# A change to a kernel

A Trainium2 kernel in raw Bass. Each change is traced through the code before it is run; then its result is given, and at the end why.

## The inputs

From the reference program:

~~~python
kernel_name = 'mk_perceiver_d2_seqx_r8_c82c2b'
~~~

The reference program's inputs, by name, type and shape:

~~~text
x: float32 [128, 32, 128]
ctx_768: float32 [128, 257, 96]
L0_xattn_Wq: float32 [128, 1024]
L0_xattn_Wk: float32 [96, 1024]
L0_xattn_Wv: float32 [96, 1024]
L0_xattn_Wo: float32 [1024, 128]
L0_xattn_bo: float32 [128]
L0_attn_Wq: float32 [128, 16, 64]
L0_attn_Wk: float32 [128, 16, 64]
L0_attn_Wv: float32 [128, 16, 64]
L0_attn_Wo: float32 [16, 64, 128]
L0_attn_proj: float32 [64, 64]
L0_attn_W1: float32 [128, 512]
L0_attn_b1: float32 [512]
L0_attn_W2: float32 [512, 128]
L0_attn_b2: float32 [128]
L0_attn_ln1_g: float32 [128]
L0_attn_ln1_b: float32 [128]
L0_attn_ln2_g: float32 [128]
L0_attn_ln2_b: float32 [128]
L0_ffn_gate_w: float32 [8, 128]
L0_ffn_w1: float32 [8, 128, 128]
L0_ffn_b1: float32 [8, 128]
L0_ffn_w2: float32 [8, 128, 128]
L0_ffn_b2: float32 [8, 128]
L0_ffn_w3: float32 [8, 128, 128]
L0_ffn_b3: float32 [8, 128]
L0_ffn_sw1: float32 [256, 128]
L0_ffn_sw2: float32 [256, 128]
L0_ffn_sw3: float32 [128, 256]
L1_xattn_q_w: float32 [128, 128]
L1_xattn_q_b: float32 [128]
L1_xattn_kv_w: float32 [96, 256]
L1_xattn_kv_b: float32 [256]
L1_xattn_proj_w: float32 [128, 128]
L1_xattn_proj_b: float32 [128]
L1_attn_Wq: float32 [128, 128]
L1_attn_Wk: float32 [128, 128]
L1_attn_Wv: float32 [128, 128]
L1_attn_Wo: float32 [128, 128]
L1_attn_bo: float32 [128]
L1_ffn_gate_w: float32 [32, 128]
L1_ffn_expert_gate: float32 [32, 64, 128]
L1_ffn_expert_up: float32 [32, 64, 128]
L1_ffn_expert_down: float32 [32, 128, 64]
L1_ffn_shared_gate_w: float32 [64, 128]
L1_ffn_shared_up_w: float32 [64, 128]
L1_ffn_shared_down_w: float32 [128, 64]
~~~

## The kernel

This version passes the check below. Parts that the changes do not touch are left out, as marked.

~~~python
from contextlib import ExitStack
import numpy as np
import concourse.bass as bass
from concourse import mybir
F32 = mybir.dt.float32
F32R = mybir.dt.float32r
ACT = mybir.ActivationFunctionType
ALU = mybir.AluOpType
AX = mybir.AxisListType
B, N, D = 128, 32, 128
P = 128
T = B * N // P
SEQ = P // N
C, CA = 96, 97
NK = 257
H = 16
HG = 4
DH0 = 64
DH1 = D // H
EPS_LN = 1e-5
# ... lines 21 to 25 left out
def at(ap, t):
    return ap[:, bass.ds(t, 1), :].rearrange("p t n -> p (t n)")
class Chain:
    def __init__(self, eng, sem, per_tile):
        self.eng, self.sem, self.per, self.base, self.n = eng, sem, per_tile, 0, 0
    def tile(self, t):
        self.base, self.n = t * self.per, 0
    def done(self, ins):
        self.n += 1
        ins.then_inc(self.sem, 1)
        self.eng.wait_ge(self.sem, self.base + self.n)
    def end(self):
        assert self.n == self.per, (self.n, self.per)
# ... lines 39 to 41 left out
        sb = lambda n, s: ctx.enter_context(nc.sbuf_tensor(n, s, F32))
        self.x = sb("x", [P, T, D])
        self.stats = sb("stats", [P, T, 6])
        self.mean = sb("mean", [P, T])
# ... lines 46 to 48 left out
        self.rstd = sb("rstd", [P, T])
        self.ident = sb("ident", [P, P])
        self.sems = []
        self.ps = ctx.enter_context(nc.psum_tensor("ps", [P, 8, 512], F32))
    def sem(self, name):
        self.sems.append(self.nc.alloc_semaphore(name))
        return self.sems[-1]
# ... lines 56 to 59 left out
def add_to_x_and_count(nc, k, chain, t, psum, bias, xs=None):
    xt = at(k.x, t)
    chain.done(nc.vector.tensor_tensor(xt, psum, xt, ALU.add))
    chain.done(nc.vector.tensor_tensor(xt, xt, bias, ALU.add))
    nc.vector.nop(nofuse=True)
    return nc.vector.bn_stats(at(k.stats, t), xt)
def rstd_dve(nc, k, dve, ln, eps):
    col = lambda n: k.stats[:, :, n:n + 1].rearrange("p t o -> p (t o)")
    h = k.half
    nc.vector.tensor_tensor(h[:, 0, :], col(1), col(4), ALU.add)
    nc.vector.tensor_tensor(h[:, 1, :], col(1), col(4), ALU.subtract)
    nc.vector.tensor_tensor(h[:, 2, :], col(2), col(5), ALU.add).then_inc(ln, 1)
    dve.wait_ge(ln, 1)
    nc.vector.tensor_scalar(k.mean[:, :], h[:, 0, :], 0.5, None, ALU.mult)
    nc.vector.tensor_tensor(h[:, 3, :], h[:, 1, :], h[:, 1, :], ALU.mult)
    nc.vector.tensor_scalar(h[:, 4, :], h[:, 2, :], 1.0 / D, eps, ALU.mult, ALU.add).then_inc(ln, 1)
    dve.wait_ge(ln, 2)
    nc.vector.scalar_tensor_tensor(k.var_eps[:, :], h[:, 3, :], 0.25, h[:, 4, :], ALU.mult, ALU.add).then_inc(ln, 1)
    dve.wait_ge(ln, 4)
    nc.vector.reciprocal(k.rstd[:, :], k.std[:, :]).then_inc(ln, 1)
    dve.wait_ge(ln, 5)
# ... lines 81 to 83 left out
def normalise(nc, k, out, t):
    return nc.vector.tensor_scalar(out, at(k.x, t), k.mean[:, bass.ds(t, 1)], k.rstd[:, bass.ds(t, 1)],
                                   ALU.subtract, ALU.mult)
def split(nc, dve, hi, lo, src, count, n):
    nc.vector.tensor_copy(hi, src).then_inc(count, 1)
    dve.wait_ge(count, n + 1)
    return nc.vector.tensor_tensor(lo, src, hi.bitcast(F32), ALU.subtract)
# ... lines 91 to 94 left out
def stage_xattn(nc, k, name, w, ctx_t, ctx_k, ctx_l, last_mask, scratch, next_loads,
                x_dram=None, ident=None):
    first = name == "l0"
    with ExitStack() as ctx:
        sb = lambda n, s: ctx.enter_context(nc.sbuf_tensor(f"{name}_{n}", s, F32))
        sem = lambda n: k.sem(f"{name}_{n}")
# ... lines 101 to 103 left out
        bo = sb("bo", [P, D])
        W = sb("W", [B, H, D])
        w_in = sem("w_in")
        ps = k.ps
        with ExitStack() as prep:
            psb = lambda n, s: prep.enter_context(nc.sbuf_tensor(f"{name}_{n}", s, F32))
            psem = lambda n: k.sem(f"{name}_{n}")
            made = psem("made")
            moved = psem("moved")
# ... lines 113 to 122 left out
                hm, qb = psb("hm", [P, H]), psb("qb", [P, 1])
# ... lines 124 to 222 left out
        xn = sb("xn", [P, D])
        xnT = sb("xnT", [P, P])
# ... lines 225 to 227 left out
        den = sb("den", [P, 2, HG])
        rden = sb("rden", [P, 2, HG])
        pT = sb("pT", [P, 2, HG * P])
# ... lines 231 to 236 left out
        S_B, T_B, A_B, O_B = 0, 4, 6, 7
        ln, xn_ok, xt_mm, xt_sb = sem("ln"), sem("xn_ok"), sem("xt_mm"), sem("xt_sb")
        q_mm, q_sb, s_mm, nm_ok = sem("q_mm"), sem("q_sb"), sem("s_mm"), sem("nm_ok")
        exp_ok, norm_ok, t_mm = sem("exp_ok"), sem("norm_ok"), sem("t_mm")
        pt_a, pt_v, o_mm, o_sb = sem("pt_a"), sem("pt_v"), sem("o_mm"), sem("o_sb")
        out_mm, x_ok, steps, last_ok = sem("out_mm"), sem("x_ok"), sem("steps"), sem("last_ok")
# ... lines 243 to 246 left out
        def tiles(eng, tile):
            tile(0, 0, 1, first=True)
            with eng.Fori(0, (T - 4) // 2) as i:
                tile(2 * i + 1, 1, i + 2)
                tile(2 * i + 2, 0, i + 2)
            tile(T - 3, 1, T // 2)
            tile(T - 2, 0, T // 2, x_after=False)
            tile(T - 1, 1, None, x_after=False, last=True)
# ... lines 255 to 280 left out
        def _(pe):
# ... lines 282 to 289 left out
            def scores(b, j, after):
                for hg in range(HG):
                    if after is not None:
                        pe.wait_ge(exp_ok, 4 * after + hg + 1)
                    last_i = nc.tensor.matmul(ps[:, S_B + hg, 0:NK], q1[:, j, hg, b, :],
                                              ctxT[:, j, b * NK:b * NK + NK], start=True, stop=True)
                    if hg % 2:
                        last_i.then_inc(s_mm, 1)
# ... lines 298 to 361 left out
        def _(dve):
# ... lines 363 to 374 left out
            def divide(u, b):
                par = b % 2
                dve.wait_ge(exp_ok, 4 * u + 4)
                chain.done(nc.vector.reciprocal(rden[:, par, :], den[:, par, :]))
                nc.vector.tensor_tensor(last_p[:, HG * b:HG * b + HG], probs[:, par, :, NK - 1], rden[:, par, :],
                                        ALU.mult)
                for hg in range(HG):
                    pr = probs[:, par, hg, 0:NK - 1]
                    last_i = nc.vector.tensor_scalar(pr, pr, rden[:, par, hg:hg + 1], None, ALU.mult)
                last_i.then_inc(norm_ok, 1)
            def residual(t):
                dve.wait_ge(out_mm, t + 1)
                add_to_x_and_count(nc, k, chain, t, ps[:, A_B, 0:D], bo[:, :]).then_inc(x_ok, 1)
# ... lines 388 to 427 left out
        def _(act):
# ... lines 429 to 431 left out
            def exps(u, par):
                for hg in range(HG):
                    if hg % 2 == 0:
                        act.wait_ge(nm_ok, 2 * u + hg // 2 + 1)
                    nc.scalar.activation(probs[:, par, hg, :], ps[:, S_B + hg, 0:NK], ACT.Exp,
                                         bias=nmax[:, par, hg:hg + 1], accum_out=den[:, par, hg:hg + 1]
                                         ).then_inc(exp_ok, 1)
            def tile(t, j, fills, first=False, x_after=True, last=False):
                for b in range(SEQ):
                    u = 4 * t + b
                    if b < SEQ - 1 or not last:
                        exps(u + 1, (b + 1) % 2)
                    act.wait_ge(t_mm, u + 1)
                    nc.scalar.copy(pT[:, 0, :], ps[:, T_B, :]).then_inc(pt_a, 1)
                    act.wait_ge(o_mm, u + 1)
                    nc.scalar.copy(oT[:, j, :, b, :], ps[0:CA, O_B, :].rearrange("c (h n) -> c h n", h=H)
                                   ).then_inc(o_sb, 1)
                    if b == SEQ - 2 and x_after:
                        turned(t + 2)
# ... lines 451 to 459 left out
def performer_weights(nc, ctx, w):
    sizes = {"wqT": [P, H // 2, D], "wkT": [P, H // 2, D], "projT": [P, DH0], "wq": [P, H * DH0], "wk": [P, H * DH0],
# ... lines 462 to 466 left out
    bufs = {n: ctx.enter_context(nc.sbuf_tensor(f"enc_{n}", size, F32)) for n, size in sizes.items()}
    return bufs, [(bufs[n], w[n]) for n in sizes]
def stage_performer(nc, k, bufs):
    HALF = 8 * DH0
    dn = float(DH0) ** -0.25
    with ExitStack() as ctx:
        sb = lambda n, s: ctx.enter_context(nc.sbuf_tensor(f"enc_{n}", s, F32))
        ps = k.ps
# ... lines 475 to 478 left out
        with ExitStack() as att:
            sb = lambda n, s: att.enter_context(nc.sbuf_tensor(f"enc_{n}", s, F32))
            sem = lambda n: k.sem(f"enc_{n}")
            wq, wk, wv, wo, blocks, mask = [bufs[n] for n in ("wq", "wk", "wv", "wo", "blocks", "mask")]
# ... lines 483 to 486 left out
            with ExitStack() as prep:
                psb = lambda n, s: prep.enter_context(nc.sbuf_tensor(f"enc_{n}", s, F32))
# ... lines 489 to 495 left out
                made, moved, ln = psem("made"), psem("moved"), psem("ln_a")
                xn_ok, xt_mm, xt_sb = psem("xn_ok_a"), psem("xt_mm_a"), psem("xt_sb_a")
                d_mm, max_ok, steps, fin = psem("d_mm"), psem("max_ok"), psem("steps_a"), psem("fin")
                block = prep.enter_context(nc.Block())
                @block.tensor
                def _(pe):
# ... lines 502 to 509 left out
                    def turn(g, j):
                        pe.wait_ge(xn_ok, g + 1)
                        for n in range(4):
                            last = nc.tensor.transpose(ps[:, 4 + j, n * P:n * P + P], xn4[:, j, n, :], k.ident[:, :])
                        last.then_inc(xt_mm, 1)
# ... lines 515 to 539 left out
                def _(dve):
# ... lines 541 to 545 left out
                    def normal(g, j):
                        for n in range(4):
                            last = normalise(nc, k, xn4[:, j, n, :], 4 * g + n)
                        last.then_inc(xn_ok, 1)
# ... lines 550 to 587 left out
            xn, xr = sb("xn", [P, D]), sb("xr", [P, D])
            xnT = sb("xnT", [P, P])
# ... lines 590 to 594 left out
            va = sb("va", [P, H, DH0 + 1])
            sm = sb("sm", [P, 4, 512])
            at_sb, atT = sb("at", [P, 1024]), sb("atT", [P, 1024])
            diag, mx, cc = sb("diag", [P, H]), sb("mx", [P, H]), sb("cc", [P, H])
# ... lines 599 to 685 left out
            def _(pe):
# ... lines 687 to 690 left out
                def step(t, front=True, x_after=True):
# ... lines 692 to 710 left out
            def _(act):
# ... lines 712 to 730 left out
                def step(t, fr=True, x_after=True):
                    act.wait_ge(qt_mm, t + 1)
                    nc.scalar.activation(qfT[:, :], both(RA), ACT.Copy, bias=EPS_KERN).then_inc(qt_ok, 1)
                    if fr:
                        for part in range(4):
                            front(t + 1, part)
                    act.wait_ge(at_mm, t + 1)
                    nc.scalar.copy(atT[:, :], both(RB)).then_inc(atT_ok, 1)
                    if fr:
                        front(t + 1, 4)
                    if x_after:
                        x_next(t + 2)
# ... lines 743 to 751 left out
            def _(dve):
# ... lines 753 to 774 left out
                def divide(t, half):
                    dve.wait_ge(o_mm, 2 * t + half + 1)
                    pair = (RB, RA)[half]
                    for par in range(2):
                        src = ps[:, pair + par, 0:260].rearrange("p (n e) -> p n e", e=65)
# ... lines 780 to 782 left out
                    for par in range(2):
                        src = ps[:, pair + par, 0:260].rearrange("p (n e) -> p n e", e=65)
# ... lines 785 to 789 left out
                def residual(t):
                    normalise(nc, k, xr[:, :], t).then_inc(xr_ok, 1)
                    dve.wait_ge(xr_ok, t + 1)
                    dve.wait_ge(wo_mm, t + 1)
                    nc.vector.tensor_tensor(at(res, t), ps[:, RA, 0:D], xr[:, :], ALU.add).then_inc(res_ok, 1)
                    dve.wait_ge(res_ok, t + 2)
                    nc.vector.nop(nofuse=True)
                    nc.vector.bn_stats(at(k.stats, t), at(res, t))
# ... lines 798 to 800 left out
                def step(t, fr=True, x_after=True):
                    if fr:
                        parts(t + 1)
                    mask_s(t, 0)
                    mask_s(t, 1)
                    if fr:
                        front_q(t + 1)
                    if x_after:
                        dve.wait_ge(xt_mm, t + 2)
                        x_norm(t + 2)
                    divide(t, 0)
                    divide(t, 1)
                    residual(t)
# ... lines 814 to 830 left out
        with ExitStack() as net:
# ... lines 832 to 840 left out
            ln, n1, n2, o1_ok = sem("ln"), sem("n1"), sem("n2"), sem("o1_ok")
# ... lines 842 to 845 left out
            def _(pe):
                def turn(t, j):
                    pe.wait_ge(stage_ok, t + 1)
                    nc.tensor.transpose(ps[:, 0, 0:P], staged[:, j, :], k.ident[:, :]).then_inc(tr_mm, 1)
# ... lines 850 to 876 left out
            def _(dve):
# ... lines 878 to 894 left out
                def count(t):
                    dve.wait_ge(y_ok, t + 1)
                    nc.vector.nop(nofuse=True)
                    nc.vector.bn_stats(at(k.stats, t), at(res, t))
# ... lines 899 to 915 left out
            def _(act):
                rstd_act(nc, k, act, ln)
                def turn(t):
                    act.wait_ge(tr_mm, t + 1)
                    nc.scalar.copy(o1T[:, :], ps[:, 0, 0:P]).then_inc(tr_ok, 1)
                def expo(t, j):
                    act.wait_ge(z_ok, t + 1)
                    nc.scalar.activation(ez[:, :], z[:, j, :], ACT.Exp).then_inc(e_ok, 1)
# ... lines 924 to 961 left out
        with ExitStack() as end:
            sem = lambda n: k.sem(f"fin_{n}")
            centred = end.enter_context(nc.sbuf_tensor("fin_centred", [P, 2, D], F32))
            ln, sub, st = sem("ln"), sem("sub"), sem("st")
# ... lines 966 to 970 left out
            def _(dve):
# ... lines 972 to 975 left out
                def add(t, j):
# ... lines 977 to 979 left out
                def count(t):
                    dve.wait_ge(st, t + 1)
                    nc.vector.nop(nofuse=True)
                    nc.vector.bn_stats(at(k.stats, t), at(k.x, t))
# ... lines 984 to 994 left out
def ranked_mask(nc, dve, count, s, gt, eq, lower, mask, n, keep, base):
    shape = [P, T, n, n]
# ... lines 997 to 1008 left out
def router_logits(nc, k, ctx, name, gate, gate_in, n_experts, logits, sb, sem):
    xn, xnT = sb("xn_r", [P, 2, D]), sb("xnT_r", [P, 2, P])
    xn_ok, xt_mm, xt_sb, lg_mm = sem("xn_ok_r"), sem("xt_mm_r"), sem("xt_sb_r"), sem("lg_mm")
    ps = k.ps
# ... lines 1013 to 1035 left out
def stage_moe0(nc, k, w):
    ED = E0 * D
    with ExitStack() as ctx:
        sb = lambda n, s: ctx.enter_context(nc.sbuf_tensor(f"m0_{n}", s, F32))
        ps = k.ps
# ... lines 1041 to 1047 left out
        with ExitStack() as r:
            rsb = lambda n, s: r.enter_context(nc.sbuf_tensor(f"m0_{n}", s, F32))
            rsem = lambda n: k.sem(f"m0_{n}")
            gate, lower = rsb("gate", [P, E0]), rsb("lower", [P, E0, E0])
            lg, mx = rsb("lg", [P, T, E0]), rsb("mx", [P, T])
            gt, eq = rsb("gt", [P, T, E0, E0]), rsb("eq", [P, T, E0, E0])
            g_in, w_in, ln, st, ex = rsem("g_in"), rsem("w_in"), rsem("ln"), rsem("st"), rsem("ex")
# ... lines 1055 to 1097 left out
        with ExitStack() as m:
            sb = lambda n, s: m.enter_context(nc.sbuf_tensor(f"m0_{n}", s, F32))
            sem = lambda n: k.sem(f"m0_{n}")
            xn, xnT = sb("xn", [P, D]), sb("xnT", [P, P])
# ... lines 1102 to 1107 left out
            H1, X3, HT, UP, XT = 0, 2, 4, 6, 7
# ... lines 1109 to 1113 left out
            def _(pe):
                def turn(t):
                    pe.wait_ge(xn_ok, t + 1)
                    nc.tensor.transpose(ps[:, XT, 0:P], xn[:, :], k.ident[:, :]).then_inc(xt_mm, 1)
# ... lines 1118 to 1127 left out
                def step(t, nxt=True):
                    pe.wait_ge(x_ok, t + 1)
# ... lines 1130 to 1137 left out
                    if nxt:
                        pe.wait_ge(xt_sb, t + 2)
# ... lines 1140 to 1156 left out
                pe.wait_ge(xt_sb, 1)
# ... lines 1158 to 1164 left out
            def _(act):
                def turn(t):
                    act.wait_ge(xt_mm, t + 1)
                    nc.scalar.copy(xnT[:, :], ps[:, XT, 0:P]).then_inc(xt_sb, 1)
# ... lines 1169 to 1173 left out
                def step(t, nxt=True):
                    if nxt:
                        turn(t + 1)
                    act.wait_ge(ht_mm, t + 1)
                    nc.scalar.copy(hT[:, :], both(HT)).then_inc(ht_ok, 1)
                    if nxt:
                        silus(t + 1)
                turn(0)
                silus(0)
                with act.Fori(0, T - 1) as t:
                    step(t)
                step(T - 1, nxt=False)
            @block.vector
            def _(dve):
                dve.sem_inc(x_ok, 1)
                dve.sem_inc(y2_ok, 1)
                chain = Chain(dve, steps, 2)
                def weigh(t):
                    dve.wait_ge(h1_mm, t + 1)
                    nc.vector.tensor_tensor(ex(z[:, :]), ex(both(H1)), col(score, t), ALU.mult).then_inc(z_raw, 1)
                    dve.wait_ge(sa_ok, t + 1)
                    nc.vector.tensor_tensor(sh[:, :], ps[:, UP, 2 * P:4 * P], sa[:, :], ALU.mult).then_inc(sh_ok, 1)
                def step(t, nxt=True, nxt2=True):
                    chain.tile(t)
                    xt = at(k.x, t)
                    dve.wait_ge(zo_mm, t + 1)
                    nc.vector.tensor_tensor(xt, ps[:, XT, P:P + D], xt, ALU.add).then_inc(x_ok, 1)
                    dve.wait_ge(x3_mm, t + 1)
                    nc.vector.tensor_tensor(ex(g3[:, :]), ex(both(X3)), col(gain, t), ALU.mult).then_inc(g3_raw, 1)
                    if nxt:
                        weigh(t + 1)
                    if nxt2:
                        dve.wait_ge(xt_mm, t + 2)
                        normalise(nc, k, xn[:, :], t + 2).then_inc(xn_ok, 1)
                    dve.wait_ge(x2_mm, t + 1)
                    nc.vector.tensor_tensor(x2[:, :], both(HT), b2[:, :], ALU.add).then_inc(y2_ok, 1)
                    dve.wait_ge(y2_ok, t + 2)
                    dve.wait_ge(g3_ok, t + 1)
                    chain.done(nc.vector.tensor_tensor(x2[:, :], x2[:, :], g3[:, :], ALU.mult))
                    nc.vector.tensor_reduce(y[:, :], x2[:, :].rearrange("p (e d) -> p d e", e=E0), AX.X,
                                            ALU.add).then_inc(x2_ok, 1)
                    dve.wait_ge(x2_ok, t + 1)
                    chain.done(nc.vector.tensor_tensor(xt, xt, y[:, :], ALU.add))
                    nc.vector.nop(nofuse=True)
                    nc.vector.bn_stats(at(k.stats, t), xt)
                    chain.end()
                normalise(nc, k, xn[:, :], 0).then_inc(xn_ok, 1)
                weigh(0)
                dve.wait_ge(xt_mm, 1)
                normalise(nc, k, xn[:, :], 1).then_inc(xn_ok, 1)
                with dve.Fori(0, T - 2) as t:
                    step(t)
                step(T - 2, nxt2=False)
                step(T - 1, nxt=False, nxt2=False)
            @block.gpsimd
            def _(pool):
                def bias1(t):
                    pool.wait_ge(z_raw, t + 1)
                    nc.gpsimd.tensor_tensor(z[:, :], z[:, :], b1[:, :], ALU.add).then_inc(z_ok, 1)
                def step(t, nxt=True):
                    nc.gpsimd.tensor_tensor(ex(mb3[:, :]), ex(b3[:, :]), col(mask, t), ALU.mult).then_inc(mb3_ok, 1)
                    pool.wait_ge(mb3_ok, t + 1)
                    pool.wait_ge(g3_raw, t + 1)
                    nc.gpsimd.tensor_tensor(g3[:, :], g3[:, :], mb3[:, :], ALU.add).then_inc(g3_ok, 1)
                    pool.wait_ge(g3_ok, t + 1)
                    if nxt:
                        bias1(t + 1)
                bias1(0)
                with pool.Fori(0, T - 1) as t:
# ... lines 1243 to 1250 stand in the diff
    with ExitStack() as ctx:
# ... lines 1252 to 1448 stand in the diff
    NU = len(UNITS)
    COLS = (E1 + 1) * I1
    NPAIR = E1 // 2
    with ExitStack() as ctx:
        sb = lambda n, s: ctx.enter_context(nc.sbuf_tensor(f"m1_{n}", s, F32))
        ps = k.ps
        comb = sb("comb", [P, T, E1 + 1])
        wg, wu, wd = sb("wg", [P, COLS]), sb("wu", [P, COLS]), sb("wd", [P, NPAIR + 1, D])
        wide = ctx.enter_context(nc.sbuf_tensor("m1_wide", [P, 4, E1 * I1], F32R))
        loads = [(wg, w["wg"]), (wu, w["wu"]), (wd, w["wd"])]
        with ExitStack() as r:
            rsb = lambda n, s: r.enter_context(nc.sbuf_tensor(f"m1_{n}", s, F32))
# ... lines 1461 to 1468 left out
            g_in, w_in, ln, st, sg = rsem("g_in"), rsem("w_in"), rsem("ln"), rsem("st"), rsem("sg")
# ... lines 1470 to 1473 left out
            def _(sp):
                sp.dma_start(gate[:, :], w["gate"]).then_inc(g_in, 16)
                sp.dma_start(lower[:, :, :], w["lower"]).then_inc(g_in, 16)
                for dst, src in loads:
                    sp.dma_start(dst[:], src).then_inc(w_in, 16)
# ... lines 1479 to 1485 left out
            def _(act):
                rstd_act(nc, k, act, ln)
# ... lines 1488 to 1491 left out
            def _(dve):
                rstd_dve(nc, k, dve, ln, EPS_LN)
                vector(dve)
                dve.wait_ge(w_in, 16 * len(loads))
                for n, src in enumerate((wg, wu)):
                    split(nc, dve, wide[:, 2 * n, :], wide[:, 2 * n + 1, :], src[:, 0:E1 * I1], halves, n)
# ... lines 1498 to 1500 left out
                nc.vector.tensor_reduce(gs[:, :, :], four, AX.X, ALU.add).then_inc(st, 1)
                dve.wait_ge(st, 1)
                ranked_mask(nc, dve, st, gs, gt[:, :, :, :], eq[:, :, :, :], lower, gm[:, :, :], 8, 4, 1)
                nc.vector.tensor_tensor(four, four, gm[:, :, :, None].to_broadcast([P, T, 8, 4]), ALU.mult).then_inc(st, 1)
# ... lines 1505 to 1514 left out
                nc.vector.scalar_tensor_tensor(rest[:, :, :], rest[:, :, :], 0.0, sc[:, :, :], ALU.is_lt,
                                               ALU.mult).then_inc(st, 1)
                dve.wait_ge(st, 10)
                nc.vector.tensor_reduce(tot[:, :], rest[:, :, :], AX.X, ALU.add).then_inc(st, 1)
# ... lines 1519 to 1521 left out
                nc.vector.reciprocal(tot[:, :], tot[:, :]).then_inc(st, 1)
# ... lines 1523 to 1525 left out
        with ExitStack() as m:
            sb = lambda n, s: m.enter_context(nc.sbuf_tensor(f"m1_{n}", s, F32))
            sem = lambda n: k.sem(f"m1_{n}")
            xn, xnT = sb("xn", [P, D]), sb("xnT", [P, 2, P])
# ... lines 1530 to 1533 left out
            (xn_ok, xt_mm, xt_sb, gu_mm, sg_ok, hh_raw, hh_ok, tr_mm, tr_ok, dn_mm, out_mm, x_ok, steps) = [sem(n) for n in (
                "xn_ok xt_mm xt_sb gu_mm sg_ok hh_raw hh_ok tr_mm tr_ok dn_mm out_mm x_ok steps").split()]
            G_B, T_B, ACC, XT = 0, 4, 6, 7
            block = m.enter_context(nc.Block())
            @block.tensor
            def _(pe):
                def turn(t):
                    pe.wait_ge(xn_ok, t + 1)
                    nc.tensor.transpose(ps[:, XT, 0:P], xn[:, :], k.ident[:, :]).then_inc(xt_mm, 1)
# ... lines 1543 to 1599 left out
            def _(act):
                def turn(t, j):
                    act.wait_ge(xt_mm, t + 1)
                    nc.scalar.copy(xnT[:, j, :], ps[:, XT, 0:P]).then_inc(xt_sb, 1)
# ... lines 1604 to 1607 left out
                def moved(g, j, v):
                    par = (NU * j + g) % 2
                    p, n = (P, 512) if UNITS[g] > 1 else (I1, P)
                    act.wait_ge(tr_mm, v + 1)
                    nc.scalar.copy(hT[0:p, par, 0:n], ps[0:p, T_B + par, 0:n]).then_inc(tr_ok, 1)
                def tile(t, j, last=False):
                    for g in range(NU):
                        v = NU * t + g
                        if g < NU - 1:
                            silu(g + 1, j, v + 1)
                        elif not last:
                            silu(0, 1 - j, v + 1)
                        if g == 1 and not last:
                            turn(t + 1, 1 - j)
                        moved(g, j, v)
# ... lines 1623 to 1630 left out
            def _(dve):
                def weights(t, j):
                    nc.vector.tensor_scalar(comb_t[:, j, :], at(comb, t), 1.0, None, ALU.mult)
                def up(g, j, v):
                    par, n = (NU * j + g) % 2, UNITS[g] * I1
                    dve.wait_ge(sg_ok, v + 1)
                    nc.vector.tensor_tensor(hh[:, par, 0:n], ps[:, G_B + 2 * par + 1, 0:n], sg[:, par, 0:n],
                                            ALU.mult).then_inc(hh_raw, 1)
                def parts(t, j):
                    dve.wait_ge(xt_sb, t + 1)
                    split(nc, dve, xh[:, j, :], xl[:, j, :], xnT[:, j, :], xh_ok, t).then_inc(xs_ok, 1)
                def out(t):
                    dve.wait_ge(dn_mm, NU * t + NU)
                    nc.vector.tensor_tensor(at(k.x, t), ps[:, ACC, 0:D], at(k.x, t), ALU.add).then_inc(x_ok, 1)
                def tile(t, j, first=False, last=False, last2=False):
                    for g in range(NU):
# ... lines 1647 to 1657 left out
                        if g == 2 and not last and not last2:
                            dve.wait_ge(xt_mm, t + 2)
                            normalise(nc, k, xn[:, :], t + 2).then_inc(xn_ok, 1)
                normalise(nc, k, xn[:, :], 0).then_inc(xn_ok, 1)
# ... lines 1662 to 1664 left out
                dve.wait_ge(xt_mm, 1)
                normalise(nc, k, xn[:, :], 1).then_inc(xn_ok, 1)
# ... lines 1667 to 1675 left out
            def _(pool):
                def weigh(g, j, v):
# ... lines 1678 to 1680 left out
                    nc.gpsimd.tensor_tensor(h, h, comb_t[:, j, EG * g:EG * g + n, None].to_broadcast([P, n, I1]),
                                            ALU.mult).then_inc(hh_ok, 1)
# ... lines 1683 to 1694 left out
def program(nc, d, out, scratch):
    with ExitStack() as ctx:
        k = Core(nc, ctx)
        with ExitStack() as layer0:
            enc, enc_loads = performer_weights(nc, layer0, {n[2:]: a for n, a in d.items() if n.startswith("e_")})
            stage_xattn(nc, k, "l0", {n[3:]: a for n, a in d.items() if n.startswith("a0_")},
                        d["ctx_t"], d["ctx_k"], d["ctx_l"], d["last_mask"], scratch, enc_loads, d["x"], d["ident"])
# ... lines 1702 to 1711 left out
def layout(v):
    f = np.float32
    rows = lambda a, n=P: np.broadcast_to(np.asarray(a), (n, np.asarray(a).shape[-1]))
    x = np.asarray(v["x"]).reshape(B * N, D)
    c = np.asarray(v["ctx_768"])
    ca = np.concatenate([c, np.ones((B, NK, 1), f)], axis=2).reshape(T, SEQ, NK, CA)
# ... lines 1718 to 1720 left out
    last_mask = np.tile(np.repeat(np.eye(2 * SEQ, SEQ, dtype=f), HG, axis=0), (HG, 1))
    pad = lambda a: np.concatenate([a, np.zeros((a.shape[0], 1), f)], axis=1)
    two = lambda a: a.reshape(H // 2, P, a.shape[1]).transpose(1, 0, 2)
    d = {"x": x, "ident": np.eye(P, dtype=f), "ctx_t": ctx_t, "ctx_k": ctx_k, "ctx_l": ctx_l,
# ... lines 1725 to 1730 left out
    kv = np.concatenate([np.asarray(v["L1_xattn_kv_w"]), np.asarray(v["L1_xattn_kv_b"])[None]], axis=0).T
# ... lines 1732 to 1734 left out
    d["a1_head_mask"] = np.repeat(np.eye(H, dtype=f), DH1, axis=0)
# ... lines 1736 to 1738 left out
    same = lambda n, size: np.repeat(np.repeat(np.eye(n, dtype=f), size, 0), size, 1)
# ... lines 1740 to 1744 left out
    d["e_mask"] = same(SEQ, N)
# ... lines 1746 to 1748 left out
    d["e_rows"] = np.stack([rows(v[n]) for n in ("L0_attn_ln1_g", "L0_attn_ln1_b", "L0_attn_b2", "L0_attn_ln2_g",
                                                 "L0_attn_ln2_b")], axis=1)
# ... lines 1751 to 1755 left out
        d["m_" + n] = rows(np.asarray(v["L0_ffn_" + n]).reshape(-1))
    d["m_gate"], d["m_lower"] = np.asarray(v["L0_ffn_gate_w"]).T, lower
    d["m_sw12"] = np.concatenate([np.asarray(v["L0_ffn_sw1"]), np.asarray(v["L0_ffn_sw2"])]).T
    d["m_sw3"] = np.asarray(v["L0_ffn_sw3"]).T.reshape(2, P, D).transpose(1, 0, 2)
    for n in "qkvo":
        d["s_w" + n] = np.asarray(v["L1_attn_W" + n]).T
    d["s_bo"] = rows(v["L1_attn_bo"])
    start = 2.0 ** (-2.0 ** (-(np.log2(H) - 3)))
# ... lines 1764 to 1770 stand in the diff
    d["g_wu"] = both("L1_ffn_expert_up", "L1_ffn_shared_up_w")
    wd = np.zeros(((E1 + 2) * I1, D), f)
    wd[:E1 * I1] = np.asarray(v["L1_ffn_expert_down"]).transpose(0, 2, 1).reshape(E1 * I1, D)
    wd[E1 * I1:(E1 + 1) * I1] = np.asarray(v["L1_ffn_shared_down_w"]).T
    d["g_wd"] = wd.reshape(E1 // 2 + 1, P, D).transpose(1, 0, 2)
    return {n: np.ascontiguousarray(a) for n, a in d.items()}
def kernel(**inputs):
    import concourse.bacc as bacc
# ... lines 1779 to 1781 left out
    aps = {n: nc.dram_tensor(f"in_{n}", a.shape, mybir.dt.from_np(a.dtype), kind="ExternalInput").ap()
           for n, a in arrays.items()}
    out = nc.dram_tensor("out_x", (B * N, D), F32, kind="ExternalOutput").ap()
# ... lines 1785 to 1787 left out
    return r.results[0]["out_x"].reshape(B, N, D)
~~~

## The check

Each version is built for the chip and then run in the instruction-level simulator with its race detector on. The run must end, and the outputs must be finite and agree with the reference within bounds. A version can fail by a data race, a semaphore race, a deadlock, NaN or inf, wrong values, a read of memory that it has not written, or a refusal by the build. The simulator fills memory that was never written with NaN and refuses most reads of bytes that still belong to an earlier tile. The race detector takes semaphore waits and drains, with what follows from them, as order. Queue order serves between TensorE's matmuls and transposes, except in the row-tile case below; on another engine it does not order a compute instruction's write after an earlier compute instruction's read, whatever the distance. It also counts as data races, when nothing orders them, two engines on one PSUM bank and 32-partition quadrant, reads included; two matmuls from different row tiles of one tiling mode into one bank and quadrant; and two Pool instructions in which different Q7 cores both read or both write the same 16 partitions, the cores being counted from each operand's start partition. A wait on an engine's compute instruction covers its earlier compute instructions. Most reads of SBUF or PSUM bytes last written under another tensor's name are refused, padding included.

## Change 1, to the kernel above

~~~diff
--- before.py
+++ after.py
@@ -1243,8 +1243,7 @@
                     step(t)
                 step(T - 1, nxt=False)
 def alibi_weights(nc, ctx, w):
-    sizes = [(n, [P, D]) for n in ("wq", "wk", "wv", "wo", "bo")] + [
-        ("alibi", [P, H, N]), ("hm", [P, H]), ("bm", [P, SEQ])]
+    sizes = [(n, [P, D]) for n in ("wq", "wk", "wv", "wo", "bo")] + [("alibi", [P, H, N]), ("hm4", [P, HG])]
     bufs = [ctx.enter_context(nc.sbuf_tensor(f"al_{n}", size, F32)) for n, size in sizes]
     return bufs, [(b, w[n]) for b, (n, size) in zip(bufs, sizes)]
 def stage_alibi(nc, k, bufs):
@@ -1252,197 +1251,187 @@
         sb = lambda n, s: ctx.enter_context(nc.sbuf_tensor(f"al_{n}", s, F32))
         sem = lambda n: k.sem(f"al_{n}")
         ps = k.ps
-        wq, wk, wv, wo, bo, alibi, hm, bm = bufs
-        xn, xnT = sb("xn", [P, D]), sb("xnT", [P, P])
-        qT = sb("qT", [P, P])
-        vbd = sb("vbd", [P, 2, H * (D + DH1)])
-        kbd = sb("kbd", [P, SEQ, H, N])
-        e, pT = sb("e", [P, H, N]), sb("pT", [P, H, N])
-        pbd = sb("pbd", [P, 2, H, SEQ, N])
-        mx, den, rec = sb("mx", [P, H]), sb("den", [P, H]), sb("rec", [P, H])
+        wq, wk, wv, wo, bo, alibi, hm4 = bufs
+        DA = DH1 + 1
+        wqs = sb("wqs", [P, D])
+        shift = sb("shift", [P, T])
+        xn, xnT = sb("xn", [P, D]), sb("xnT", [P, 2, P])
+        kq = sb("kq", [P, 2, P])
+        kbd = sb("kbd", [P, SEQ, HG, N])
+        va = sb("va", [P, 2, H, DA])
+        e, pT = sb("e", [P, H, N]), sb("pT", [P, 2, H, N])
+        mx, rec = sb("mx", [P, H]), sb("rec", [P, H])
+        o = sb("o", [P, H, DH1])
         aT = sb("aT", [P, P])
-        zero_ok = sem("zero_ok")
-        (ln, xn_ok, xt_mm, xt_sb, kq_mm, v_mm, k_ok, q_ok, v_ok, s_mm, sub_ok, exp_ok, pt_ok, pbd_ok, o_mm, at_ok,
-         wo_mm, x_ok, steps, steps_x) = [sem(n) for n in (
-             "ln xn_ok xt_mm xt_sb kq_mm v_mm k_ok q_ok v_ok s_mm sub_ok exp_ok pt_ok pbd_ok o_mm at_ok "
-             "wo_mm x_ok steps steps_x").split()]
-        XT, K_B, Q_B, S_B, O_B, WO, V_B = range(7)
+        (ln, set_ok, xn_ok, xt_mm, xt_sb, kq_mm, kq_ok, v_mm, v_ok, kbd_ok, bo_ok, s_mm, mx_ok, sub_ok, exp_ok, pt_ok,
+         o_mm, rec_ok, o_ok, at_mm, at_ok, wo_mm, x_ok) = [sem(n) for n in (
+             "ln set_ok xn_ok xt_mm xt_sb kq_mm kq_ok v_mm v_ok kbd_ok bo_ok s_mm mx_ok sub_ok exp_ok pt_ok "
+             "o_mm rec_ok o_ok at_mm at_ok wo_mm x_ok").split()]
+        S_B, KQ_B, V_B, O_B, X_B = 0, 4, 5, 6, 7
+        A_AT, W_AT = P, 2 * P
+        by_head = lambda ap: ap.rearrange("p (g f) n -> p g f n", g=HG)
+        s_all = ps[:, S_B:S_B + HG, 0:HG * N].rearrange("p g (f n) -> p g f n", f=HG)
         block = ctx.enter_context(nc.Block())
-        def tiles(eng, step):
-            step(0, 0, first=True)
-            with eng.Fori(0, (T - 4) // 2) as i:
-                for j in (1, 0):
-                    step(2 * i + 2 - j, j)
-            step(T - 3, 1, nxt3=False)
-            step(T - 2, 0, nxt2=False, nxt3=False)
-            step(T - 1, 1, nxt=False, nxt2=False, nxt3=False)
+        def steps(step):
+            everything = lambda d: True
+            def within(t):
+                return lambda d: 0 <= t + d < T
+            for t in range(-3, 2):
+                step(t, t % 2, within(t))
+            return everything, within
+        def run(eng, step):
+            everything, within = steps(step)
+            with eng.Fori(0, (T - 6) // 2) as i:
+                step(2 * i + 2, 0, everything)
+                step(2 * i + 3, 1, everything)
+            for t in range(T - 4, T + 1):
+                step(t, t % 2, within(t))
         @block.tensor
         def _(pe):
-            def turn(t):
-                pe.wait_ge(xn_ok, t + 1)
-                nc.tensor.transpose(ps[:, XT, 0:P], xn[:, :], k.ident[:, :]).then_inc(xt_mm, 1)
-            def keys_queries(t):
+            def scores(t):
+                pe.wait_ge(sub_ok, t + 1)
+                for hg in range(HG):
+                    r = N * hg
+                    for b in range(SEQ):
+                        nc.tensor.matmul(ps[N * b:N * b + N, S_B + hg, 0:HG * N], k.ident[r:r + N, r:r + N],
+                                         alibi[r:r + N, HG * hg:HG * hg + HG, :], start=True, stop=False)
+                pe.wait_ge(kbd_ok, t + 1)
+                for hg in range(HG):
+                    r = N * hg
+                    for b in range(SEQ):
+                        last = nc.tensor.matmul(ps[N * b:N * b + N, S_B + hg, 0:HG * N], kq[r:r + N, 1, N * b:N * b + N],
+                                                kbd[r:r + N, b, :, :], start=False, stop=True)
+                last.then_inc(s_mm, 1)
+            def keys_queries(t, j):
                 pe.wait_ge(xt_sb, t + 1)
-                nc.tensor.matmul(ps[:, K_B, 0:P], wk[:, :], xnT[:, :], start=True, stop=True)
-                nc.tensor.matmul(ps[:, Q_B, 0:P], wq[:, :], xnT[:, :], start=True, stop=True).then_inc(kq_mm, 1)
-            def value(t):
-                nc.tensor.matmul(ps[:, V_B, 0:P], xnT[:, :], wv[:, :], start=True, stop=True).then_inc(v_mm, 1)
-            def scores(t):
-                pe.wait_ge(q_ok, t + 1)
-                pe.wait_ge(k_ok, t + 1)
-                for b in range(SEQ):
-                    last = nc.tensor.matmul(ps[N * b:N * b + N, S_B, :], qT[:, N * b:N * b + N],
-                                            kbd[:, b, :, :], start=True, stop=True)
-                last.then_inc(s_mm, 1)
+                nc.tensor.matmul(ps[:, KQ_B, 0:P], wk[:, :], xnT[:, j, :], start=True, stop=True)
+                nc.tensor.matmul(ps[:, KQ_B, P:2 * P], wqs[:, :], xnT[:, j, :], start=True, stop=True).then_inc(kq_mm, 1)
+            def value(t, j):
+                pe.wait_ge(v_ok, t + 1)
+                nc.tensor.matmul(ps[:, V_B, 0:P], xnT[:, j, :], wv[:, :], start=True, stop=True).then_inc(v_mm, 1)
             def values(t, j):
-                pe.wait_ge(pbd_ok, t + 2)
-                pe.wait_ge(v_ok, t + 1)
-                blocks = vbd[:, j, 0:H * D].rearrange("p (h c) -> p h c", h=H)
+                pe.wait_ge(pt_ok, t + 1)
+                pe.wait_ge(v_ok, t + 2)
                 for h in range(H):
-                    last = nc.tensor.matmul(ps[:, O_B, 0:P], blocks[:, h, :],
-                                            pbd[:, j, h, :, :].rearrange("p b n -> p (b n)"),
-                                            start=h == 0, stop=h == H - 1)
+                    for b in range(SEQ):
+                        r = N * b
+                        last = nc.tensor.matmul(ps[r:r + N, O_B, DA * h:DA * h + DA], pT[r:r + N, j, h, :],
+                                                va[r:r + N, j, h, :], start=True, stop=True)
                 last.then_inc(o_mm, 1)
-            def out(t):
-                pe.wait_ge(at_ok, t + 1)
-                pe.wait_ge(x_ok, t + 1)
-                nc.tensor.matmul(ps[:, WO, 0:D], aT[:, :], wo[:, :], start=True, stop=True).then_inc(wo_mm, 1)
-            def step(t, j, first=False, nxt=True, nxt2=True, nxt3=True):
-                if nxt:
-                    pe.wait_ge(sub_ok, 2 * t + 2)
+            def step(t, j, has):
+                if has(1):
                     scores(t + 1)
-                if nxt2:
-                    keys_queries(t + 2)
-                if not first:
-                    out(t - 1)
-                values(t, j)
-                if nxt2:
-                    pe.wait_ge(v_ok, t + 2)
-                    value(t + 2)
-                if nxt3:
-                    turn(t + 3)
-            pe.sem_inc(o_mm, 2)
-            turn(0)
-            keys_queries(0)
-            value(0)
-            turn(1)
-            scores(0)
-            keys_queries(1)
-            pe.wait_ge(v_ok, 1)
-            value(1)
-            turn(2)
-            tiles(pe, step)
-            out(T - 1)
+                if has(-1):
+                    pe.wait_ge(o_ok, t)
+                    pe.wait_ge(x_ok, t)
+                    nc.tensor.transpose(ps[:, X_B, A_AT:A_AT + P], o[:, :, :].rearrange("p h d -> p (h d)"),
+                                        k.ident[:, :]).then_inc(at_mm, 1)
+                if has(3):
+                    pe.wait_ge(xn_ok, t + 4)
+                    nc.tensor.transpose(ps[:, X_B, 0:P], xn[:, :], k.ident[:, :]).then_inc(xt_mm, 1)
+                if has(2):
+                    keys_queries(t + 2, j)
+                    value(t + 2, j)
+                if has(-1):
+                    pe.wait_ge(at_ok, t)
+                    if has(3):
+                        pe.wait_ge(xt_sb, t + 4)
+                    nc.tensor.matmul(ps[:, X_B, W_AT:W_AT + D], aT[:, :], wo[:, :], start=True, stop=True).then_inc(wo_mm, 1)
+                if has(0):
+                    values(t, j)
+            pe.wait_ge(set_ok, 3)
+            run(pe, step)
         @block.scalar
         def _(act):
+            def normal(t):
+                nc.scalar.activation(xn[:, :], at(k.x, t), ACT.Identity, bias=shift[:, bass.ds(t, 1)],
+                                     scale=k.rstd[:, bass.ds(t, 1)]).then_inc(xn_ok, 1)
+            def step(t, j, has):
+                if has(3):
+                    act.wait_ge(xt_mm, t + 4)
+                if has(-1):
+                    act.wait_ge(at_mm, t)
+                    nc.scalar.copy(aT[:, :], ps[:, X_B, A_AT:A_AT + P]).then_inc(at_ok, 1)
+                if has(3):
+                    nc.scalar.copy(xnT[:, 1 - j, :], ps[:, X_B, 0:P]).then_inc(xt_sb, 1)
+                if has(1):
+                    act.wait_ge(v_mm, t + 2)
+                    nc.scalar.copy(va[:, 1 - j, :, 0:DH1],
+                                   ps[:, V_B, 0:P].rearrange("p (h d) -> p h d", h=H)).then_inc(v_ok, 1)
+                if has(2):
+                    act.wait_ge(kq_mm, t + 3)
+                    nc.scalar.copy(kq[:, :, :], ps[:, KQ_B, 0:2 * P].rearrange("p (a q) -> p a q", a=2)).then_inc(kq_ok, 1)
+                if has(1):
+                    act.wait_ge(sub_ok, t + 2)
+                    nc.scalar.activation(e[:, :, :], e[:, :, :], ACT.Exp).then_inc(exp_ok, 1)
+                if has(4):
+                    normal(t + 4)
+            act.sem_inc(v_ok, 1)
             rstd_act(nc, k, act, ln)
-            def turn(t):
-                act.wait_ge(xt_mm, t + 1)
-                nc.scalar.copy(xnT[:, :], ps[:, XT, 0:P]).then_inc(xt_sb, 1)
-            def query(t):
-                act.wait_ge(kq_mm, t + 1)
-                nc.scalar.mul(qT[:, :], ps[:, Q_B, 0:P], DH1 ** -0.5).then_inc(q_ok, 1)
-            def value(t, j):
-                act.wait_ge(v_mm, t + 1)
-                nc.scalar.copy(vbd[:, j, :].rearrange("p (h c) -> p h c", h=H)[:, :, 0:DH1],
-                               ps[:, V_B, 0:P].rearrange("p (h d) -> p h d", h=H)).then_inc(v_ok, 1)
-            def expo(t):
-                act.wait_ge(sub_ok, 2 * t + 2)
-                nc.scalar.activation(e[:, :, :], e[:, :, :], ACT.Exp).then_inc(exp_ok, 1)
-            def moved(t):
-                act.wait_ge(o_mm, t + 3)
-                nc.scalar.copy(aT[:, :], ps[:, O_B, 0:P]).then_inc(at_ok, 1)
-            def step(t, j, first=False, nxt=True, nxt2=True, nxt3=True):
-                if nxt2:
-                    query(t + 2)
-                if not first:
-                    moved(t - 1)
-                if nxt:
-                    expo(t + 1)
-                if nxt2:
-                    value(t + 2, j)
-                if nxt3:
-                    turn(t + 3)
-            turn(0)
-            query(0)
-            act.wait_ge(zero_ok, 1)
-            value(0, 0)
-            turn(1)
-            query(1)
-            expo(0)
-            value(1, 1)
-            turn(2)
-            tiles(act, step)
-            moved(T - 1)
+            act.wait_ge(set_ok, 3)
+            normal(0)
+            run(act, step)
         @block.vector
         def _(dve):
+            nc.vector.memset(va[:, :, :, DH1:DA], 1.0).then_inc(set_ok, 1)
+            nc.vector.tensor_scalar(wqs[:, :], wq[:, :], DH1 ** -0.5, None, ALU.mult).then_inc(set_ok, 1)
+            rstd_dve(nc, k, dve, ln, EPS_LN)
+            nc.vector.scalar_tensor_tensor(shift[:, :], k.mean[:, :], -1.0, k.rstd[:, :], ALU.mult,
+                                           ALU.mult).then_inc(set_ok, 1)
+            def exponents(t):
+                dve.wait_ge(s_mm, t + 1)
+                nc.vector.tensor_reduce(by_head(mx[:, :, None])[:, :, :, 0], s_all, AX.X, ALU.max).then_inc(mx_ok, 1)
+                dve.wait_ge(mx_ok, t + 1)
+                dve.wait_ge(pt_ok, t)
+                nc.vector.tensor_tensor(by_head(e[:, :, :]), s_all,
+                                        by_head(mx[:, :, None]).to_broadcast([P, HG, HG, N]),
+                                        ALU.subtract).then_inc(sub_ok, 1)
+            def residual(t):
+                dve.wait_ge(bo_ok, t + 1)
+                dve.wait_ge(wo_mm, t + 1)
+                xt = at(k.x, t)
+                nc.vector.tensor_tensor(xt, ps[:, X_B, W_AT:W_AT + D], xt, ALU.add).then_inc(x_ok, 1)
+            def turn(t, j):
+                dve.wait_ge(exp_ok, t + 1)
+                nc.vector.transpose(pT[:, j, :, :].rearrange("p h n -> p (h n)"),
+                                    e[:, :, :].rearrange("p h n -> p (h n)")).then_inc(pt_ok, 1)
+            def count(t):
+                dve.wait_ge(x_ok, t + 2)
+                nc.vector.nop(nofuse=True)
+                nc.vector.bn_stats(at(k.stats, t), at(k.x, t))
+            def divide(t):
+                dve.wait_ge(o_mm, t + 1)
+                src = ps[:, O_B, 0:H * DA].rearrange("p (h d) -> p h d", h=H)
+                nc.vector.reciprocal(rec[:, :, None], src[:, :, DH1:DA]).then_inc(rec_ok, 1)
+                dve.wait_ge(rec_ok, t + 1)
+                nc.vector.tensor_tensor(o[:, :, :], src[:, :, 0:DH1], rec[:, :, None].to_broadcast([P, H, DH1]),
+                                        ALU.mult).then_inc(o_ok, 1)
+            def step(t, j, has):
+                if has(1):
+                    exponents(t + 1)
+                if has(-1):
+                    residual(t - 1)
+                if has(1):
+                    turn(t + 1, 1 - j)
+                if has(-1):
+                    count(t - 1)
+                if has(0):
+                    divide(t)
+            dve.sem_inc(sub_ok, 1)
             dve.sem_inc(x_ok, 1)
-            nc.vector.memset(vbd[:, :, :], 0.0).then_inc(zero_ok, 1)
-            rstd_dve(nc, k, dve, ln, EPS_LN)
-            soft, outs = Chain(dve, steps, 4), Chain(dve, steps_x, 2)
-            hk = [P, H, N]
-            def keys(t):
-                dve.wait_ge(kq_mm, t + 1)
-                shape = [P, SEQ, H, N]
-                nc.vector.tensor_tensor(kbd[:, :, :, :], ps[:, K_B, 0:P].rearrange("p (b n) -> p b n", b=SEQ)[
-                    :, :, None, :].to_broadcast(shape), hm[:, None, :, None].to_broadcast(shape), ALU.mult).then_inc(k_ok, 1)
-            def exponents(t):
-                soft.tile(t)
-                dve.wait_ge(s_mm, t + 1)
-                nc.vector.tensor_tensor(e[:, :, :], ps[:, S_B, :].rearrange("p (h n) -> p h n", h=H), alibi[:, :, :],
-                                        ALU.add).then_inc(sub_ok, 1)
-                dve.wait_ge(sub_ok, 2 * t + 1)
-                soft.done(nc.vector.tensor_reduce(mx[:, :], e[:, :, :], AX.X, ALU.max))
-                nc.vector.tensor_tensor(e[:, :, :], e[:, :, :], mx[:, :, None].to_broadcast(hk),
-                                        ALU.subtract).then_inc(sub_ok, 1)
-            def spread(t, j):
-                dve.wait_ge(exp_ok, t + 1)
-                soft.done(nc.vector.tensor_reduce(den[:, :], e[:, :, :], AX.X, ALU.add))
-                soft.done(nc.vector.reciprocal(rec[:, :], den[:, :]))
-                soft.done(nc.vector.tensor_tensor(e[:, :, :], e[:, :, :], rec[:, :, None].to_broadcast(hk), ALU.mult))
-                dve.wait_ge(pbd_ok, t + 1)
-                nc.vector.transpose(pT[:, :, :].rearrange("p h n -> p (h n)"),
-                                    e[:, :, :].rearrange("p h n -> p (h n)")).then_inc(pt_ok, 1)
-                soft.end()
-            def residual(t):
-                outs.tile(t)
-                dve.wait_ge(wo_mm, t + 1)
-                add_to_x_and_count(nc, k, outs, t, ps[:, WO, 0:D], bo[:, :]).then_inc(x_ok, 1)
-            def step(t, j, first=False, nxt=True, nxt2=True, nxt3=True):
-                if nxt:
-                    dve.wait_ge(pt_ok, t + 1)
-                    exponents(t + 1)
-                if nxt2:
-                    keys(t + 2)
-                if nxt3:
-                    dve.wait_ge(xt_mm, t + 3)
-                    normalise(nc, k, xn[:, :], t + 3).then_inc(xn_ok, 1)
-                if nxt:
-                    spread(t + 1, 1 - j)
-                if not first:
-                    residual(t - 1)
-            normalise(nc, k, xn[:, :], 0).then_inc(xn_ok, 1)
-            dve.wait_ge(xt_mm, 1)
-            normalise(nc, k, xn[:, :], 1).then_inc(xn_ok, 1)
-            keys(0)
-            dve.wait_ge(xt_mm, 2)
-            normalise(nc, k, xn[:, :], 2).then_inc(xn_ok, 1)
-            exponents(0)
-            keys(1)
-            spread(0, 0)
-            tiles(dve, step)
-            residual(T - 1)
+            run(dve, step)
         @block.gpsimd
         def _(pool):
-            pool.sem_inc(pbd_ok, 1)
-            shape = [P, H, SEQ, N]
-            with pool.Fori(0, T // 2) as i:
-                for j in range(2):
-                    t = 2 * i + j
-                    pool.wait_ge(pt_ok, t + 1)
-                    pool.wait_ge(o_mm, t + 1)
-                    nc.gpsimd.tensor_tensor(pbd[:, j, :, :, :], pT[:, :, None, :].to_broadcast(shape),
-                                            bm[:, None, :, None].to_broadcast(shape), ALU.mult).then_inc(pbd_ok, 1)
+            def step(t, j, has):
+                if has(2):
+                    pool.wait_ge(kq_ok, t + 3)
+                    shape = [P, SEQ, HG, N]
+                    nc.gpsimd.tensor_tensor(kbd[:, :, :, :], kq[:, 0, :].rearrange("p (b n) -> p b n", b=SEQ)[
+                        :, :, None, :].to_broadcast(shape), hm4[:, None, :, None].to_broadcast(shape),
+                        ALU.mult).then_inc(kbd_ok, 1)
+                    xt = at(k.x, t + 2)
+                    nc.gpsimd.tensor_tensor(xt, xt, bo[:, :], ALU.add).then_inc(bo_ok, 1)
+            run(pool, step)
 def stage_moe1(nc, k, w):
     EG = 8
     UNITS = [8, 8, 8, 8, 1]
@@ -1764,7 +1753,7 @@
     slopes = np.array([start * start ** i for i in range(H)], f)
     rel = np.abs(np.arange(N)[None, :] - np.arange(N)[:, None]).astype(f)
     d["s_alibi"] = np.tile(-slopes[None, :, None] * rel[:, None, :], (SEQ, 1, 1))
-    d["s_hm"], d["s_bm"] = d["a1_head_mask"], np.repeat(np.eye(SEQ, dtype=f), N, axis=0)
+    d["s_hm4"] = np.tile(np.repeat(np.eye(HG, dtype=f), DH1, axis=0), (HG, 1))
     both = lambda e, sh: np.concatenate([np.asarray(v[e]).reshape(E1 * I1, D), np.asarray(v[sh])]).T
     d["g_gate"], d["g_lower"] = np.asarray(v["L1_ffn_gate_w"]).T, lower
     d["g_wg"] = both("L1_ffn_expert_gate", "L1_ffn_shared_gate_w")
~~~

### Trace

1. Hunks in order.
- `alibi_weights`: drops `hm` and `bm`, adds `hm4` [P,4].
- `stage_alibi` buffers: new `wqs`, `shift`, `kq`, `va`, `o`; `xnT` and `pT` get two slots; `vbd`, `pbd` and `den` are gone. Scores use banks 0-3, KQ bank 4, V bank 5, O bank 6, and X_B bank 7 holds three regions.
- `steps`/`run`: one schedule for all engines.
- PE: alibi is added by identity matmuls, with 32-row tiles for scores and values.
- ACT: normalises, moves `aT`, `xnT`, `va` and `kq`, and does the exp.
- DVE: setup, max/subtract, residual, transpose, count, divide.
- Pool: builds `kbd` and adds `bo` to x.
- `layout`: `s_hm4` replaces `s_hm` and `s_bm`.

2. Loop coverage. T = 128*32/128 = 32. Static steps run t = -3..1, `Fori(0, 13)` gives t = 2..27, then t = 28..32. At t = 27, t+4 = 31 < 32, so `everything` is right; at t = 2, t-1 = 1. Every tile is met once per part. `normal(0)` stands before the loop because `has(4)` starts at tile 1.

3. Mask and head layout. `hm4` is tile(repeat(eye(4), 8), 4): [128,4], one where (p%32)//8 == f. Head 4*hg+f occupies rows 32*hg+8*f, so `kbd[r:r+N, b]` against `kq[r:r+N, 1, ...]` gives four heads in bank hg. `ident[r:r+N, r:r+N]` times alibi rows r.. returns alibi row i; the rows repeat every 32. Shapes are 128 columns on both sides. The values are right.

4. Row tiles. Are two row tiles ever in one bank and quadrant? For scores, bank hg is only fed from row tile hg, quadrant b. For values, quadrant b of bank 6 is only fed from rows 32b. No clash. The first wave uses start=True and the second start=False on the same cells; the PSUM page of the Trainium skill says a start clears bits per bank and quadrant, and no other start comes between the two waves there. In O_B, 16 finished groups on disjoint 9-column ranges lose only bits, not data.

5. Setup. `set_ok` reaches 3 after memset, `wqs` and `shift`; `shift` follows `rstd_dve`, which ends at `dve.wait_ge(ln, 5)`. PE and ACT both wait for 3. `va` column 8 is 1.0 and copies touch only 0:8.

6. `v_ok` is pre-incremented to 1, so va(u) leaves it at u+2. `value(u)` waits u+1, meaning va(u-1) was copied out of bank 5. `values(t)` waits t+2, meaning va(t) is there. Slot reuse: ACT in step t writes va(t+1) over va(t-1), read by PE `values(t-1)`. `v_mm` precedes that read, but `act.wait_ge(at_mm, t)` refers to the transpose in PE step t, after it. Closed for t >= 1; earlier steps have no earlier reader.

7. `kbd` and `kq`. kbd(u+1) needs kq_ok u+2, which needs kq_mm u+2, issued by PE after scores(u). That covers the readers of kbd(u) and of the q half; the Pool read of kq(u) is covered since scores(u) waited `kbd_ok`. The Pool `bo` add on x(u) waits kq_ok u+1, and ACT's read of x(u) in `normal(u)` lies two steps before that copy.

8. `sub_ok`, which is also pre-incremented. `dve.sem_inc(sub_ok, 1)` makes it 1; `exponents(u)` increments once, at the subtraction, so it reaches u+2 when e(u) is ready. PE `scores(u)` waits u+1: exponents(u-1) is done, which is right for reusing banks 0-3. ACT in step t treats tile u = t+1 with:
`act.wait_ge(sub_ok, t + 2)`, that is u+1.
That value is reached when exponents(u-1) has finished, not exponents(u). In numbers: t = -1, u = 0, the wait is for 1, met by the `sem_inc` alone. At t = 5, u = 6, the wait is for 7, while exponents(5) gives 7 and exponents(6) gives 8.

9. Does some other ACT wait imply the subtraction of tile 0? Step -1 waits xt_mm >= 3, v_mm >= 1 and kq_mm >= 2. All are PE instructions of step -1 or before. PE step -1 runs scores(0) behind sub_ok >= 1 and kbd_ok >= 1; then the transpose behind xn_ok >= 3; then keys_queries(1) behind xt_sb >= 2; then value(1) behind v_ok >= 2. None waits for exponents(0). In the middle, PE step t issues scores(t+1), which needs sub_ok t+2 and kbd_ok t+2; `o_ok` t and `at_ok` t concern tile t-1. So nothing orders ACT's in-place exp of `e` against DVE's write of e(u) for the same u.

10. What shows? From s_mm = 1, DVE needs a 512-element reduce and then a 512-element subtraction, both out of PSUM, each above 0.6 µs. ACT meanwhile waits for a transpose and matmuls, and makes three copies before its exp. The two land near each other. The race detector has an unordered write/write and write/read pair on `e` in either arrival order. If exp went clearly first, tile 0 would read bytes of `e` not yet written under that name, a different message for the same fault.

11. Remaining places. `mx`: reduce(u+1) waits s_mm, behind sub_ok u+2, so the reader of mx(u) is done. `e` against the transpose: `dve.wait_ge(pt_ok, t)`. `rec` and `o`: divide(t) waits o_mm t+1, after PE waited o_ok t and transposed o. `pT` slot: residual's wo_mm wait follows values(t-1).

12. Bank 7. The xn transpose follows xn_ok, issued by ACT after its previous copy. ACT waits both xt_mm and at_mm before reading. The output matmul waits at_ok and xt_sb. PE's next write waits x_ok t, which is residual(t-2) done. At t = 1, the first `o` transpose follows scores(2), whose kbd_ok 3 needs ACT's kq copy of step 0, later than its xnT copy. Clean. No wait exceeds its supply, and no hang appears.

13. Weighing. One fault stands: the exp's `sub_ok` wait is one short of the pre-incremented count, in every tile. The missing order exists on every schedule; an unwritten read or wrong values depend on timing. The forecast is a data race on `e` between ScalarE and VectorE, with a refused read as the next likely form.

Verdict before the run: it fails with a data race (chance of passing: 3 in 100).

### Result

The version failed with a data race.

~~~text
RaceCondition: Single-core race (core 0)
READ(al_e) without proper synchronization with prior op WRITE(al_e) which is DVE instruction #4443, but this READ is only synchronized with DVE instructions through #4441.
Prior Instruction I-7699 : DVE TensorTensor wait:S[al_pt_ok]>=0 out=[dt.float32@al_e_set:[[512, 128], [1, 512]]] in=[dt.float32@ps_set:[[4096, 128], [512, 4], [1, 128]], dt.float32@al_mx_set:[[16, 128], [1, 16], [0, 32]]] op=AluOpType.subtract  update:S[al_sub_ok]++1
Current Instruction I-7559 : ACT Activation wait:S[al_sub_ok]>=1 out=[dt.float32@al_e_set:[[512, 128], [1, 512]]] in=[dt.float32@al_e_set:[[512, 128], [1, 512]], 0, 1, 0] func=ActivationFunctionType.Exp  update:S[al_exp_ok]++1
~~~

## Trying a fix

Step 8 found this fault. The message's ACT wait `S[al_sub_ok]>=1` is the tile 0 exp, and DVE #4443 is the subtraction writing `al_e`, past the synchronized #4441. The exp of tile t + 1 must wait for t + 3. No other printed `sub_ok` wait has this slip.

~~~diff
--- before.py
+++ after.py
@@ -1363,5 +1363,5 @@
                     nc.scalar.copy(kq[:, :, :], ps[:, KQ_B, 0:2 * P].rearrange("p (a q) -> p a q", a=2)).then_inc(kq_ok, 1)
                 if has(1):
-                    act.wait_ge(sub_ok, t + 2)
+                    act.wait_ge(sub_ok, t + 3)
                     nc.scalar.activation(e[:, :, :], e[:, :, :], ACT.Exp).then_inc(exp_ok, 1)
                 if has(4):
~~~

With the first count supplied by `sem_inc`, `exponents(t + 1)` leaves `sub_ok` at t + 3, so the exp follows the subtraction. The longer wait closes no cycle: that subtraction needs scores(t + 1), whose `kbd_ok` rests on the kq copy of ACT's previous step, and the previous `exp_ok`. The last exp waits for 33, which 32 subtractions and the first increment supply. A fault hidden behind the first message, in bank 7 or a reused slot, remains the main risk. Chance of passing: 88 in 100.

The patched version passed the check.

The run confirms that the one changed wait is enough for this check; the patched version was not run on a chip. The patch cures the fault and undoes nothing else of the change. It gives up an overlap that was never safe, the exp of a tile beside its own subtraction. Bank 7 and the reused slots, which the forecast held open, raised no report. The printed code shows no other place to mend.

## Why change 1 failed

The rule: a wait for at least a count orders its engine behind a producer only if the count cannot be reached without that producer. Both counts can be read in the printed code. Before the change `sub_ok` had no pre-increment and rose twice per tile, so the old `act.wait_ge(sub_ok, 2 * t + 2)` could be met only after the subtraction of its own tile.

A chip is open to the same fault: the Trainium skill's architecture overview says engines run in parallel and synchronise only through semaphores, so exp can read `e` before or during the subtraction that writes it (not run).

The trace in hindsight. Step 8 decided it, with the wait that the pre-increment alone can meet. Step 9 ruled out indirect cover through the other waits. Recounted: the tile numbers, the `sub_ok` values 7 and 8 at t = 5, and the step -1 waits all agree.

The result settles step 10's doubt about the form: the read of `al_e` was reported as a race, not as an unwritten read. The patched version keeps every other wait, those named in steps 6, 7, 11 and 12 included, and passed with them as they stand.

To carry over. When a change pre-increments a semaphore so that one consumer's wait can lag a tile, recount every other consumer's wait on it at the first tile: a wait that the pre-increment alone can meet orders nothing against the producer.
